# A change to a kernel

A Trainium2 kernel in raw Bass. Each change is traced through the code before it is run; then its result is given, and at the end why.

## The inputs

From the reference program:

~~~python
kernel_name = 'mk_conv_preact_d2_conv_nchw1024_r4_456f6f'
~~~

The reference program's inputs, by name, type and shape:

~~~text
x: float32 [16, 256, 32, 32]
L0_conv_W1: float32 [8, 16, 256]
L0_conv_b1: float32 [8, 16]
L0_conv_W2: float32 [8, 256, 16]
L0_conv_b2: float32 [8, 256]
L0_conv_Wg: float32 [8, 256]
L0_conv_bg: float32 [8]
L1_conv_in_proj_w: float32 [768, 256]
L1_conv_in_proj_b: float32 [768]
L1_conv_dw_w: float32 [256, 1, 3]
L1_conv_dw_b: float32 [256]
L1_conv_dbc_w: float32 [34, 256]
L1_conv_dbc_b: float32 [34]
L1_conv_A_log: float32 [2, 8]
L1_conv_Dparam: float32 [2]
L1_conv_mobius: float32 [2, 4]
L1_conv_out_proj_w: float32 [256, 256]
L1_conv_out_proj_b: float32 [256]
~~~

## The kernel

This version passes the check below. Parts that the changes do not touch are left out, as marked.

~~~python
import numpy as np
from contextlib import ExitStack
import concourse.bass as bass
from concourse import mybir
F32 = mybir.dt.float32
U32 = mybir.dt.uint32
ALU = mybir.AluOpType
ACT = mybir.ActivationFunctionType
AX = mybir.AxisListType
P = 128
B, C, IMG = 16, 256, 32
N = IMG * IMG
CT = C // P
H, S = 2, 8
E, R = 8, 16
NB = 2
PH = B // NB
NT = N // P
L = 16
CPT = P // L
NC = N // L
K1 = 1 + 2 * S
ROW = NB * (P + K1)
Q = NB * NT
HALF = 512
EPS = 1e-5
SEG, CUM, TOT = 0, Q * L, Q * L + Q
EEW = TOT + Q * CPT
# ... lines 29 to 36 left out
PRM_P, PRM_A, PRM_B, PRM_BIAS, PRM_W = 0, 2, 4, 6, 12
# ... lines 38 to 42 left out
    part = dict(
        ident=r == c, after=same & (r > c), upto=same & (r <= c), ones=np.ones((P, P)),
        group=((r // 8) == (c // 8)) / 8.0, before=c < r, notbefore=c >= r,
        fromstart=(r % L) <= c[:, :L], chunk=(r // L) == c[:, :CPT], causal=same & (c >= r),
        diag=(r % L) == c[:, :L],
        gridcol=np.concatenate([gx.reshape(NT, P).T, gy.reshape(NT, P).T], 1))
    table = np.concatenate([part[k].astype(np.float32) for k in CONST_WIDTHS], 1)
    return np.ascontiguousarray(table)
def build(nc, x_d, w1g_d, b1g_d, w2_d, b2_d, inw_d, inb_d, dww_d, dwb_d, dbcw_d, dbcb_d, alog_d,
          dpar_d, mob_d, outw_d, outb_d, const_d, out_d):
    with ExitStack() as ctx:
        def sb(name, width, dt=F32):
            return ctx.enter_context(nc.sbuf_tensor(name, [P, width], dt))
        def sem(name):
            return ctx.enter_context(nc.semaphore(name))
        def v(tensor, off, *dims, parts=P, p0=0):
            width = tensor.shape[1]
            assert off + sum(st_ * (n_ - 1) for st_, n_ in dims) < width if isinstance(off, int) else True, (tensor.name, off, dims)
            return bass.AP(tensor, p0 * width + off, [[width, parts]] + [list(d) for d in dims])
        xt_d = nc.dram_tensor("xt_scratch", [H * N, ROW], F32)
        yt_d = nc.dram_tensor("yt_scratch", [H * N, NB * P], F32)
        cd_d = nc.dram_tensor("cd_scratch", [H * N, S * NB], F32)
        cst = sb("cst", CONST_W)
        inw = sb("inw", CT * 3 * C)
        outw = sb("outw", CT * C)
        dbcw = sb("dbcw", CT * H * K1)
        small = sb("small", 96)
        xb = [sb("xb0", NB * CT * N), sb("xb1", NB * CT * N)]
        wsc = sb("wsc", NB * CT * 2 * C)
        xs = sb("xs", CT * (N + 2))
        xf = sb("xf", CT * N)
        stage = sb("stage", NT * H * ROW)
        xp = sb("xp", H * NT * ROW)
        crow = sb("crow", H * NT * L * S * NB)
        big = sb("big", S * EEW + S * Q * L)
# ... lines 78 to 86 left out
        ch = sb("ch", 4 * 2 * P)
        gt = sb("gt", NB * CT * N)
        rs = sb("rs", NB * CT * N)
        prm = sb("prm", B * PRM_W)
        pcur = sb("pcur", 2 * NB * PRM_W)
        idx = sb("idx", H * NT, U32)
        W_OFF = S * EEW
        INB, DWW, DWB, OUTB, DBCB, ANEG, DPAR, MOB = 0, 6, 12, 14, 16, 50, 66, 68
        pj = [ctx.enter_context(nc.psum_tensor(f"pj{i}", [P, HALF], F32)) for i in range(4)]
        tp = [ctx.enter_context(nc.psum_tensor(f"tp{i}", [P, HALF], F32)) for i in range(2)]
        sg = ctx.enter_context(nc.psum_tensor("sg", [P, HALF], F32))
        st = ctx.enter_context(nc.psum_tensor("st", [P, HALF], F32))
        def const(name, *dims, off=0, parts=P):
            width = CONST_WIDTHS[name]
            return v(cst, CONST_AT[name] + off, *(dims or ((1, width),)), parts=parts)
        weights_in = sem("weights_in")
        x_in = [[sem(f"x_in{par}{b}") for b in range(NB)] for par in range(2)]
        out_stored = [[sem(f"out_stored{par}{b}") for b in range(NB)] for par in range(2)]
# ... lines 105 to 112 stand in the diff
        setup_v = sem("setup_v")
        setup_a = sem("setup_a")
        setup_p = sem("setup_p")
        setup_g = sem("setup_g")
# ... lines 117 to 130 stand in the diff
        sp_a = sem("sp_a")
        r_ready = sem("r_ready")
        sg_full = sem("sg_full")
# ... lines 134 to 137 left out
        m_step = sem("m_step")
        mblk_ready = sem("mblk_ready")
        st_full = sem("st_full")
# ... lines 141 to 154 stand in the diff
            eng.wait_ge(semaphore, value)
        def first(i):
            return isinstance(i, int) and i == 0
        def last_phase(i):
            return isinstance(i, int) and i == PH - 1
# ... lines 160 to 165 left out
        def x_view(par, b, ct, off=0, n=N):
            return v(xb[par], (b * CT + ct) * N + off, (1, n))
        x_dram = x_d.rearrange("b (t p) n -> p b t n", p=P)
        out_dram = out_d.rearrange("b (t p) n -> p b t n", p=P)
        block = ctx.enter_context(nc.Block())
        @block.sync
        def _(sp):
            def bcast(src, n):
                return bass.AP(src.tensor, 0, [[0, P], [1, n]])
            def load_x(i, par, b):
                at = i * NB + b
# ... lines 177 to 195 left out
            sp.dma_start(v(xp, 272, (1, 136), parts=1), b1g_d).then_inc(weights_in, 16)
            sp.dma_start(v(xp, 408, (1, C)), w2_d).then_inc(weights_in, 16)
            sp.dma_start(v(xp, 664, (1, C), parts=E), b2_d).then_inc(weights_in, 16)
            for i in range(2, PH + 2):
                sp.wait_ge(stats_done, i - 1)
                sp.wait_ge(stats_done_a, i - 1)
                for b in range(NB):
                    load_x(i % PH, i % 2, b)
            def load_rows(i):
                sp.wait_ge(rows_scattered, 256 * (i + 1))
                if first(i):
                    sp.wait_ge(params_ready, 1)
                else:
# ... lines 209 to 239 stand in the diff
                cycle(t * 2 + 2, 0, t + 1, True)
            for i in range(PH - 3, PH):
                cycle(i, i % 2, i // 2, i < PH - 2)
            for par in range(2):
                for b in range(NB):
                    sp.wait_ge(out_stored[par][b], 16 * (PH // 2))
        @block.gpsimd
        def _(pool):
            pool.wait_ge(params_ready, 1)
            def hold(semaphore, value):
                if isinstance(value, int) and value <= 0:
# ... lines 251 to 275 stand in the diff
                        k = h * NT + nt
# ... lines 277 to 294 stand in the diff
                        last = nc.gpsimd.tensor_tensor(
                            v(big, W_OFF + (s * Q + b * NT) * L, (L, NT), (1, L)),
# ... lines 297 to 323 stand in the diff
            def did(ins):
                ins.then_inc(setup_a, 1)
            act.wait_ge(weights_in, 16 * 16)
            did(nc.scalar.activation(v(small, ANEG, (1, 16)), v(small, ANEG, (1, 16)), ACT.Exp))
            act.wait_ge(setup_v, V_MOB)
            did(nc.scalar.activation(v(small, MOB + 10, (1, 2)), v(small, MOB + 8, (1, 2)), ACT.Sqrt))
            act.wait_ge(setup_g, 1)
            for k in range(4):
                last = nc.scalar.copy(v(crow, k * HALF, (1, HALF)), pj[k][:, :])
            did(last)
            for i in range(PH):
                act.wait_ge(x_in[i % 2][1], 16 * (i // 2 + 1))
# ... lines 336 to 339 left out
                nc.scalar.activation(v(gt, N, (1, N)), src, ACT.Square, accum_out=v(rs, 408 + i, (1, 1))).then_inc(stats_done_a, 1)
# ... lines 341 to 343 left out
            did(nc.scalar.activation(v(bc8, 0, (1, E), parts=B), v(bc8, 0, (1, E), parts=B), ACT.Exp,
                                     bias=v(bc8, 140, (1, 1), parts=B), accum_out=v(bc8, 141, (1, 1), parts=B)))
            act.wait_ge(setup_p, P_EXPERT)
            did(nc.scalar.activation(v(dts, 96, (1, 32)), v(tp[1], 0, (1, 32)), ACT.Exp, scale=-1.0))
            act.wait_ge(setup_v, V_VAR2)
            did(nc.scalar.activation(v(dts, 0, (1, 32)), v(dts, 0, (1, 32)), ACT.Sqrt))
# ... lines 350 to 365 stand in the diff
                    nc.scalar.activation(v(xf, ot * N, (1, N)), v(xf, ot * N, (1, N)), ACT.Silu,
                                         bias=v(small, DWB + ot, (1, 1))).then_inc(xf_ready, 1)
            def softplus(i):
# ... lines 369 to 372 left out
            def decays(i, h):
                act.wait_ge(sg_full, i * H + h + 1)
                if h == 0:
                    wait(act, y_full, i * Y_U)
                else:
                    act.wait_ge(w_ready, i * H + h)
                    act.wait_ge(hs_ready, (i * H + h) * NB * S)
                for s in range(S):
# ... lines 381 to 417 stand in the diff
                        act.wait_ge(o_full, i * O_U + k + 1)
                        nc.scalar.activation(v(rs, (b * CT + ot) * N + nt * HALF, (1, HALF)), pj[k % 4][:, :], ACT.Silu,
                                             bias=v(small, OUTB + ot, (1, 1))).then_inc(o_drained, 1)
# ... lines 421 to 444 stand in the diff
            n = [0]
            def link(ins):
                n[0] += 1
# ... lines 448 to 510 left out
                nc.vector.scalar_tensor_tensor(v(mblk, 2 * (N - P), (1, P)), span(lo, hi), mine, const("before"), ALU.is_le, ALU.mult, accum_out=count(2))
# ... lines 512 to 527 left out
            U = CT * B
            MEAN, SQ, T = 1024, 1024 + U, 1024 + 2 * U
# ... lines 530 to 598 left out
            nc.vector.tensor_copy(per_image(PRM_B), v(dts, 192, (B, CT), (1, B)))
            dve.wait_ge(setup_p, 6)
            link(nc.vector.tensor_tensor(v(prm, PRM_BIAS, (1, 6), (PRM_W, B)), v(tp[1], 0, (B, 6), (1, B)),
                                         v(small, INB, (1, 6), (0, B)), ALU.add))
            nc.vector.memset(v(m16, 0, (1, 1)), 0.0).then_inc(params_ready, 1)
# ... lines 604 to 610 stand in the diff
            def convolve(i, b):
                for ot in range(CT):
                    step = (i * NB + b) * CT * 3 + ot * 3
                    dve.wait_ge(a_drained, i * A_U + b * 4 + ot * 2 + 2)
                    wait(dve, x_full, (i * NB + b) * NT)
                    dst = v(xf, ot * N, (1, N))
                    tap = lambda k: v(xs, ot * (N + 2) + k, (1, N))
                    wt = lambda k: v(small, DWW + ot * 3 + k, (1, 1))
                    nc.vector.tensor_scalar(dst, tap(0), wt(0), None, ALU.mult).then_inc(conv_step, 1)
# ... lines 620 to 635 stand in the diff
            def part(h, off):
                return h * NT * ROW + NB * P + off
            def softplus(i):
# ... lines 639 to 641 left out
                wait(dve, sg_full, i * H)
                for h in range(H):
                    raw = v(xp, part(h, 0), (1, NB), (ROW, NT))
                    last = nc.vector.scalar_tensor_tensor(v(dts, AXO + h * Q, (NT, NB), (1, NT)), raw, -1.0, raw, ALU.mult, ALU.max)
                last.then_inc(sp_v, 1)
                dve.wait_ge(sp_a, i * 2 + 1)
                nc.vector.tensor_scalar(d(WO), d(UO), 1.0, None, ALU.add).then_inc(sp_v, 1)
# ... lines 649 to 703 left out
            def token_weights(i, h):
# ... lines 705 to 707 left out
                nc.vector.tensor_tensor(W, W, v(bc8, DB, (1, S), (S, Q), (0, L)), ALU.mult).then_inc(m_step, 1)
                dve.wait_ge(m_step, ih * 3 + 1)
                nc.vector.tensor_reduce(m16[:, :], v(big, W_OFF, (1, Q * L), (Q * L, S)), AX.X, ALU.add).then_inc(m_step, 1)
                dve.wait_ge(m_step, ih * 3 + 2)
                nc.vector.scalar_tensor_tensor(v(m16, 0, (L, Q), (1, L)), const("diag", (0, Q), (1, L)),
                                               v(small, DPAR + h, (1, 1)), v(m16, 0, (L, Q), (1, L)),
                                               ALU.mult, ALU.add).then_inc(m_step, 1)
                dve.wait_ge(m_step, ih * 3 + 3)
# ... lines 716 to 740 stand in the diff
                    dve.wait_ge(o_drained, i * O_U + b * 4 + ot * 2 + 2)
                    nc.vector.tensor_tensor(x_view(par, b, ot), x_view(par, b, ot), v(rs, (b * CT + ot) * N, (1, N)),
                                            ALU.add).then_inc(out_ready, 1)
            def cycle(i, par, half):
                more = not last_phase(i)
# ... lines 746 to 777 stand in the diff
            U = CT * B
            MEAN, T = 1024, 1024 + 2 * U
            pe.wait_ge(weights_in, 16 * 16)
            pe.wait_ge(setup_v, V_DIAG)
            for k in range(4):
                last = nc.tensor.matmul(pj[k][:, :], const("ones"), v(big, k * HALF, (1, HALF)), start=True, stop=True)
            last.then_inc(setup_g, 1)
            pe.wait_ge(setup_v, V_STATS)
            nc.tensor.matmul(v(tp[0], 0, (1, 2 * U)), const("group"), v(rs, MEAN, (1, 2 * U)), start=True, stop=True).then_inc(setup_p, 1)
# ... lines 787 to 804 left out
            for ot in range(6):
                for ct in range(CT):
                    last = nc.tensor.matmul(v(tp[1], ot * B, (1, B)), v(inw, ct * 3 * C + ot * P, (1, P)),
# ... lines 808 to 810 left out
            def pj_slot(k, own, own_base, before):
                if k < 4:
                    if before:
                        wait(pe, before[0], before[1] - 3 + k)
                else:
                    pe.wait_ge(own, own_base + k - 3)
                return pj[k % 4]
            def tp_slot(k, own, own_base, before):
                if k < 2:
                    if before:
                        wait(pe, before[0], before[1] - 1 + k)
# ... lines 822 to 836 stand in the diff
                    o = tp_slot(nt, x_drained, i * X_U + b * NT, before)
                    tile = lambda ct: v(xf, ct * N + nt * P, (1, P))
                    for ct in range(CT):
                        nc.tensor.transpose(v(o, ct * P, (1, P)), tile(ct), const("ident"))
                    for ct in range(CT):
                        last = nc.tensor.matmul(v(o, 2 * P, (1, H * K1)), tile(ct), v(dbcw, ct * H * K1, (1, H * K1)),
                                                start=(ct == 0), stop=(ct == CT - 1))
                    last.then_inc(x_full, 1)
            def segments(i, h):
                wait(pe, ee_ready, i * H + h)
                nc.tensor.matmul(v(sg, SEG, (1, Q * L)), const("after"), v(rseg, h * Q * L, (1, Q * L)), start=True, stop=True)
# ... lines 848 to 852 left out
            def chunk_sums(i, h, b):
                wait(pe, hs_ready, ((i * H + h) * NB + b) * S)
                pe.wait_ge(blk_ready, (i * H + h) * 2 + 1)
                for g in range(NT):
                    last = nc.tensor.matmul(v(st, g * CPT * S, (1, CPT * S)), x_rows(h, b, g),
                                            v(bblk, (b * NT + g) * CPT * S, (1, CPT * S)), start=True, stop=True)
                last.then_inc(st_full, 1)
            def turn(i, h, k, before):
                b, gp = divmod(k, 4)
                o = tp_slot(k, t_drained, i * T_U + h * 8, before)
                if gp == 0:
                    pe.wait_ge(blk_ready, (i * H + h) * 2 + 2)
                    pe.wait_ge(hs_ready, ((i * H + h) * NB + b + 1) * S)
                nc.tensor.transpose(v(o, 0, (1, P)), v(cblk, (b * NT + 2 * gp) * CPT * S, (1, P)), const("ident"))
                nc.tensor.transpose(v(o, P, (1, P)), v(hs, (b * (NC + 1) + 2 * gp * CPT) * S, (1, P)), const("ident")).then_inc(t_full, 1)
            def result(i, h, k, before):
                b, gp = divmod(k, 4)
                u = h * 8 + k
                if gp == 0:
                    pj_slot(2 * b + 1, None, None, before)
                    pe.wait_ge(mblk_ready, i * H + h + 1)
                pe.wait_ge(t_drained, i * T_U + u + 1)
                for e in range(2):
                    g = 2 * gp + e
                    d = v(pj[2 * b + e], gp * P, (1, P))
                    nc.tensor.matmul(d, v(mblk, (b * NT + g) * P, (1, P)), x_rows(h, b, g), start=True, stop=False)
                    half_rows = dict(parts=64, p0=64 * e)
                    last = nc.tensor.matmul(d, v(ch, (u % CH) * 2 * P, (1, P), **half_rows),
# ... lines 881 to 906 stand in the diff
                    last.then_inc(y_full, 1)
            def output(i, before):
# ... lines 909 to 915 stand in the diff
                                                v(gt, (b * CT + h) * N + nt * HALF, (1, HALF)), start=(h == 0), stop=(h == CT - 1))
# ... lines 917 to 951 stand in the diff
V_STATS = 63
V_VAR1 = 67
# ... lines 954 to 979 left out
        inw=by_tile(w[L1 + "in_proj_w"].T),
# ... lines 981 to 1001 left out
~~~

## The check

Each version is built for the chip and then run in the instruction-level simulator with its race detector on. The run must end, and the outputs must be finite and agree with the reference within bounds. A version can fail by a data race, a semaphore race, a deadlock, NaN or inf, wrong values, a read of memory that it has not written, or a refusal by the build. The simulator fills memory that was never written with NaN and refuses most reads of bytes that still belong to an earlier tile. The race detector takes semaphore waits and drains, with what follows from them, as order. Queue order serves between TensorE's matmuls and transposes, except in the row-tile case below; on another engine it does not order a compute instruction's write after an earlier compute instruction's read, whatever the distance. It also counts as data races, when nothing orders them, two engines on one PSUM bank and 32-partition quadrant, reads included; two matmuls from different row tiles of one tiling mode into one bank and quadrant; and two Pool instructions in which different Q7 cores both read or both write the same 16 partitions, the cores being counted from each operand's start partition. A wait on an engine's compute instruction covers its earlier compute instructions. Most reads of SBUF or PSUM bytes last written under another tensor's name are refused, padding included.

## Change 1, to the kernel above

~~~diff
--- before.py
+++ after.py
@@ -105,8 +105,8 @@
         rows_scattered = sem("rows_scattered")
         rows_in = sem("rows_in")
         c_stored = sem("c_stored")
-        crow_in = sem("crow_in")
-        y_stored = sem("y_stored")
+        crow_in = [sem(f"crow_in{h}") for h in range(H)]
+        y_stored = [sem(f"y_stored{h}") for h in range(H)]
         y_gathered = sem("y_gathered")
         stats_done = sem("stats_done")
         stats_done_a = sem("stats_done_a")
@@ -117,14 +117,17 @@
         params_ready = sem("params_ready")
         pcur_ready = sem("pcur_ready")
         wa_ready = sem("wa_ready")
-        wc_ready = sem("wc_ready")
+        wg_ready = sem("wg_ready")
+        wr_ready = sem("wr_ready")
         a_full, a_drained = sem("a_full"), sem("a_drained")
         g_full, g_drained = sem("g_full"), sem("g_drained")
+        e_full, e_drained = sem("e_full"), sem("e_drained")
         o_full, o_drained = sem("o_full"), sem("o_drained")
         r_drained = sem("r_drained")
         x_full, x_drained = sem("x_full"), sem("x_drained")
         t_full, t_drained = sem("t_full"), sem("t_drained")
         y_full, y_drained = sem("y_full"), sem("y_drained")
+        stage_ready = sem("stage_ready")
         conv_step = sem("conv_step")
         xf_ready = sem("xf_ready")
         sp_v = sem("sp_v")
@@ -141,14 +144,14 @@
         hs_ready = sem("hs_ready")
         ch_used = sem("ch_used")
         g_ready = sem("g_ready")
-        z_half = sem("z_half")
         z_ready = sem("z_ready")
         x1_ready = sem("x1_ready")
         out_ready = sem("out_ready")
         pool_passed = sem("pool_passed")
-        A_U, R_U, G_U, O_U = NB * 4, H * NB * 2, NB * 8, NB * 4
+        A_U, R_U, G_U, E_U, O_U = NB * 4, H * NB * 2, NB * 4, NB * 4, NB * 4
         X_U, T_U, Y_U = NB * NT, H * NB * NT // 2, NB * H * 2
         CH = 4
+        AHEAD = 2
         def wait(eng, semaphore, value):
             if isinstance(value, int) and value <= 0:
                 return
@@ -209,31 +212,42 @@
                     sp.wait_ge(ch_used, T_U * i)
                 sp.dma_start(v(xp, 0, (ROW, H * NT), (1, ROW)),
                              bass.AP(xt_d, 0, [[ROW, P], [P * ROW, H * NT], [1, ROW]])).then_inc(rows_in, 16)
+            def store_c(i):
                 sp.wait_ge(rows_in, 16 * (i + 1))
                 sp.dma_start(bass.AP(cd_d, 0, [[S * NB, P], [P * S * NB, H * NT], [1, S * NB]]),
                              v(xp, NB * (P + 1 + S), (ROW, H * NT), (1, S * NB))).then_inc(c_stored, 16)
+            def load_c(i):
                 sp.wait_ge(c_stored, 16 * (i + 1))
-                for c in range(CPT):
-                    run = L * S * NB
-                    sp.dma_start(v(crow, 0, (run, H * NT), (1, run), parts=L, p0=c * L),
-                                 bass.AP(cd_d, c * run, [[0, L], [CPT * run, H * NT], [1, run]])).then_inc(crow_in, 16)
+                run = L * S * NB
+                for h in range(H):
+                    for c in range(CPT):
+                        sp.dma_start(v(crow, h * NT * run, (run, NT), (1, run), parts=L, p0=c * L),
+                                     bass.AP(cd_d, (h * NT * CPT + c) * run, [[0, L], [CPT * run, NT], [1, run]])).then_inc(crow_in[h], 16)
+            def store_out(i, par, b):
+                sp.wait_ge(out_ready, (i * NB + b + 1) * CT)
+                at = i * NB + b
+                dst = out_dram[:, at:at + 1] if isinstance(at, int) else out_dram[:, bass.ds(at, 1)]
+                sp.dma_start(dst, v(xb[par], b * CT * N, (CT * N, 1), (N, CT), (1, N))).then_inc(out_stored[par][b], 16)
             def cycle(i, par, half, more):
                 for h in range(H):
                     sp.wait_ge(r_drained, i * R_U + (h + 1) * 4)
                     sp.dma_start(bass.AP(yt_d, h * N * NB * P, [[NB * P, P], [P * NB * P, NT], [1, NB * P]]),
-                                 v(rs, h * NT * NB * P, (NB * P, NT), (1, NB * P))).then_inc(y_stored, 16)
+                                 v(rs, h * NT * NB * P, (NB * P, NT), (1, NB * P))).then_inc(y_stored[h], 16)
                 if not last_phase(i):
                     load_rows(i + 1)
-                for b in range(NB):
-                    sp.wait_ge(out_ready, (i * NB + b + 1) * CT)
-                    at = i * NB + b
-                    dst = out_dram[:, at:at + 1] if isinstance(at, int) else out_dram[:, bass.ds(at, 1)]
-                    sp.dma_start(dst, v(xb[par], b * CT * N, (CT * N, 1), (N, CT), (1, N))).then_inc(out_stored[par][b], 16)
+                store_out(i, par, 0)
+                if not last_phase(i):
+                    store_c(i + 1)
+                store_out(i, par, 1)
+                if not last_phase(i):
+                    load_c(i + 1)
                 if more:
                     for b in range(NB):
                         sp.wait_ge(out_stored[par][b], 16 * (half + 1))
                         load_x(i + 2, par, b)
             load_rows(0)
+            store_c(0)
+            load_c(0)
             cycle(0, 0, 0, True)
             with sp.Fori(0, (PH - 4) // 2) as t:
                 cycle(t * 2 + 1, 1, t, True)
@@ -251,25 +265,26 @@
                     return
                 pool.wait_ge(semaphore, value)
                 pool.sem_inc(pool_passed, 1)
-            def scaled(i, par, b, col, n, ready):
+            def scaled(par, b, slot, col, ready):
                 for ct in range(CT):
-                    last = nc.gpsimd.tensor_scalar(v(wsc, (b * CT + ct) * 2 * C, (1, n)), v(inw, ct * 3 * C + col, (1, n)),
+                    last = nc.gpsimd.tensor_scalar(v(wsc, (b * CT + ct) * 2 * C + slot * C, (1, C)), v(inw, ct * 3 * C + col, (1, C)),
                                                    v(pcur, (par * NB + b) * PRM_W + PRM_P + ct, (1, 1)), 0.0,
                                                    ALU.mult, ALU.add)
                 last.then_inc(ready, 1)
-            def weights_a(i, par):
-                hold(pcur_ready, i + 1)
+            def weights_x(i, par, b):
                 if not first(i):
-                    hold(g_full, G_U * (i - 1))
+                    hold(g_full, (i - 1) * G_U + (b + 1) * 4)
+                scaled(par, b, 0, 0, wa_ready)
+            def weights_gate(i, par, b):
+                hold(a_full, i * A_U + (b + 1) * 4)
+                scaled(par, b, 0, 2 * C, wg_ready)
+            def weights_residual(i, par):
+                hold(e_full, i * E_U)
                 for b in range(NB):
-                    scaled(i, par, b, 0, C, wa_ready)
-            def weights_g(i, par):
-                hold(a_full, A_U * (PH if last_phase(i) else i + 2))
-                for b in range(NB):
-                    scaled(i, par, b, C, 2 * C, wc_ready)
-            def scatter(i):
-                for nt in range(NT):
-                    hold(x_drained, i * X_U + NT + nt + 1)
+                    scaled(par, b, 1, C, wr_ready)
+            def scatter(i, tiles):
+                for nt in tiles:
+                    hold(stage_ready, i * NT + nt + 1)
                     if nt == 0:
                         hold(rows_in, 16 * i)
                     for h in range(H):
@@ -277,18 +292,19 @@
                         pool.indirect_dma_start(
                             out=xt_d.ap(), out_offset=bass.IndirectOffsetOnAxis(ap=idx[:, k:k + 1], axis=0),
                             in_=v(stage, (nt * H + h) * ROW, (1, ROW)), in_offset=None).then_inc(rows_scattered, 16)
-            def gather(i):
-                hold(y_stored, 32 * (i + 1))
-                hold(mblk_ready, H * (i + 1))
-                hold(hs_ready, H * NB * S * (i + 1))
-                for h in range(H):
-                    for nt in range(NT):
-                        k = h * NT + nt
-                        pool.indirect_dma_start(
-                            out=v(big, k * NB * P, (1, NB * P)), out_offset=None, in_=yt_d.ap(),
-                            in_offset=bass.IndirectOffsetOnAxis(ap=idx[:, k:k + 1], axis=0)).then_inc(y_gathered, 16)
+            def gather(i, h):
+                hold(y_stored[h], 16 * (i + 1))
+                if h == 0:
+                    hold(mblk_ready, H * (i + 1))
+                    hold(hs_ready, H * NB * S * (i + 1))
+                for nt in range(NT):
+                    k = h * NT + nt
+                    pool.indirect_dma_start(
+                        out=v(big, k * NB * P, (1, NB * P)), out_offset=None, in_=yt_d.ap()[0:(h + 1) * N],
+                        in_offset=bass.IndirectOffsetOnAxis(ap=idx[:, k:k + 1], axis=0)).then_inc(y_gathered, 16)
             def weigh(i, h):
                 hold(ee_ready, i * H + h + 1)
+                hold(crow_in[h], 16 * CPT * (i + 1))
                 hold(m_step, (i * H + h) * 3)
                 for s in range(S):
                     for b in range(NB):
@@ -297,27 +313,42 @@
                             v(big, s * EEW + SEG + b * NT * L, (L, NT), (1, L)),
                             v(crow, h * NT * L * S * NB + s * NB + b, (L * S * NB, NT), (S * NB, L)), ALU.mult)
                 last.then_inc(w_ready, 1)
-            def residual(i, par):
-                for b in range(NB):
-                    hold(g_full, i * G_U + (b + 1) * 8)
-                    for ct in range(CT):
-                        o = (par * NB + b) * PRM_W
-                        last = nc.gpsimd.tensor_scalar(x_view(par, b, ct), x_view(par, b, ct), v(pcur, o + PRM_A + ct, (1, 1)),
-                                                       v(pcur, o + PRM_B + ct, (1, 1)), ALU.mult, ALU.add)
-                    last.then_inc(x1_ready, 1)
+            def residual(i, par, b):
+                hold(e_full, i * E_U + 6 + 2 * b)
+                for ct in range(CT):
+                    o = (par * NB + b) * PRM_W
+                    last = nc.gpsimd.tensor_scalar(x_view(par, b, ct), x_view(par, b, ct), v(pcur, o + PRM_A + ct, (1, 1)),
+                                                   v(pcur, o + PRM_B + ct, (1, 1)), ALU.mult, ALU.add)
+                last.then_inc(x1_ready, 1)
             def cycle(i, par, half):
-                if not last_phase(i):
-                    weights_a(i + 1, 1 - par)
-                hold(crow_in, 16 * CPT * (i + 1))
+                more = not last_phase(i)
+                if more:
+                    hold(pcur_ready, i + 2)
+                    weights_x(i + 1, 1 - par, 0)
                 weigh(i, 0)
+                if more:
+                    weights_x(i + 1, 1 - par, 1)
+                weights_residual(i, par)
                 weigh(i, 1)
-                weights_g(i, par)
-                if not last_phase(i):
-                    scatter(i + 1)
-                gather(i)
-                residual(i, par)
-            weights_a(0, 0)
-            scatter(0)
+                if more:
+                    weights_gate(i + 1, 1 - par, 0)
+                    weights_gate(i + 1, 1 - par, 1)
+                gather(i, 0)
+                if more:
+                    scatter(i + 1, range(0, 2))
+                gather(i, 1)
+                if more:
+                    scatter(i + 1, range(2, 6))
+                residual(i, par, 0)
+                if more:
+                    scatter(i + 1, range(6, NT))
+                residual(i, par, 1)
+            hold(pcur_ready, 1)
+            for b in range(NB):
+                weights_x(0, 0, b)
+            for b in range(NB):
+                weights_gate(0, 0, b)
+            scatter(0, range(NT))
             phases(pool, cycle)
         @block.scalar
         def _(act):
@@ -350,16 +381,15 @@
             act.wait_ge(params_ready, 1)
             def bias(par, b, ot):
                 return v(pcur, (par * NB + b) * PRM_W + PRM_BIAS + ot, (1, 1))
-            def project(i, par, b):
+            def project(i, par, b, ot):
                 act.wait_ge(pcur_ready, i + 1)
-                for ot in range(CT):
-                    if b or not first(i):
-                        act.wait_ge(conv_step, (i * NB + b - 1) * CT * 3 + (ot + 1) * 3)
-                    for nt in range(2):
-                        k = b * 4 + ot * 2 + nt
-                        act.wait_ge(a_full, i * A_U + k + 1)
-                        nc.scalar.activation(v(xs, ot * (N + 2) + 1 + nt * HALF, (1, HALF)), pj[k % 4][:, :], ACT.Silu,
-                                             bias=bias(par, b, ot)).then_inc(a_drained, 1)
+                if b or not first(i):
+                    act.wait_ge(conv_step, (i * NB + b - 1) * CT * 3 + (ot + 1) * 3)
+                for nt in range(2):
+                    k = b * 4 + ot * 2 + nt
+                    act.wait_ge(a_full, i * A_U + k + 1)
+                    nc.scalar.activation(v(xs, ot * (N + 2) + 1 + nt * HALF, (1, HALF)), pj[k % 4][:, :], ACT.Silu,
+                                         bias=bias(par, b, ot)).then_inc(a_drained, 1)
             def convolved(i, b):
                 for ot in range(CT):
                     act.wait_ge(conv_step, (i * NB + b) * CT * 3 + (ot + 1) * 3)
@@ -381,37 +411,58 @@
                     last = nc.scalar.activation(v(big, s * EEW, (1, EEW)), v(sg, 0, (1, EEW)), ACT.Exp,
                                                 scale=v(small, ANEG + h * S + s, (1, 1)))
                 last.then_inc(ee_ready, 1)
+            def rows_out(i, b):
+                if b == 0:
+                    wait(act, rows_scattered, 256 * i)
+                for nt in range(NT):
+                    act.wait_ge(x_full, i * X_U + b * NT + nt + 1)
+                    o = nt * H * ROW
+                    nc.scalar.copy(v(stage, o + b * P, (ROW, H), (1, P)), v(tp[nt % 2], 0, (P, H), (1, P)))
+                    nc.scalar.copy(v(stage, o + NB * P + b, (ROW, H), (NB, K1)),
+                                   v(tp[nt % 2], 2 * P, (K1, H), (1, K1))).then_inc(x_drained, 1)
+            def turned(i, h, ks):
+                for k in ks:
+                    u = h * 8 + k
+                    act.wait_ge(t_full, i * T_U + u + 1)
+                    wait(act, ch_used, i * T_U + u + 1 - CH)
+                    nc.scalar.copy(v(ch, (u % CH) * 2 * P, (1, 2 * P)), v(tp[u % 2], 0, (1, 2 * P))).then_inc(t_drained, 1)
+            def result(i, h, b):
+                if h == 0 and b == 0:
+                    wait(act, out_ready, i * NB * CT)
+                act.wait_ge(ch_used, i * T_U + (h * NB + b) * 4 + 4)
+                for e in range(2):
+                    k = (h * NB + b) * 2 + e
+                    nc.scalar.copy(v(rs, (h * NT + e) * NB * P + b * P, (2 * NB * P, 4), (1, P)),
+                                   v(pj[k % 4], 0, (P, 4), (1, P))).then_inc(r_drained, 1)
             def results(i, h):
-                if h == 0:
-                    wait(act, out_ready, i * NB * CT)
+                turned(i, h, range(0, 4 + AHEAD))
+                result(i, h, 0)
+                turned(i, h, range(4 + AHEAD, 8))
+                result(i, h, 1)
+            def gate(i, par, units):
+                for k in units:
+                    b, ct, nt = k // 4, k // 2 % 2, k % 2
+                    if k == 0:
+                        wait(act, o_full, i * O_U)
+                    act.wait_ge(g_full, i * G_U + k + 1)
+                    nc.scalar.activation(v(gt, (b * CT + ct) * N + nt * HALF, (1, HALF)), pj[k % 4][:, :], ACT.Silu,
+                                         bias=bias(par, b, 4 + ct)).then_inc(g_drained, 1)
+            def gate_again(i):
                 for b in range(NB):
-                    act.wait_ge(ch_used, i * T_U + (h * NB + b) * 4 + 4)
-                    for e in range(2):
-                        k = (h * NB + b) * 2 + e
-                        nc.scalar.copy(v(rs, (h * NT + e) * NB * P + b * P, (2 * NB * P, 4), (1, P)),
-                                       v(pj[k % 4], 0, (P, 4), (1, P))).then_inc(r_drained, 1)
-            def gate_and_residual(i, par, b):
-                if b == 0:
-                    wait(act, o_full, i * O_U)
-                for ct in range(CT):
-                    for nt in range(2):
-                        k = b * 8 + ct * 2 + nt
-                        act.wait_ge(g_full, i * G_U + k + 1)
-                        nc.scalar.activation(v(gt, (b * CT + ct) * N + nt * HALF, (1, HALF)), pj[k % 4][:, :], ACT.Silu,
-                                             bias=bias(par, b, 4 + ct)).then_inc(g_drained, 1)
-                    act.wait_ge(g_drained, i * G_U + b * 8 + ct * 2 + 2)
-                    g = v(gt, (b * CT + ct) * N, (1, N))
-                    nc.scalar.activation(g, g, ACT.Silu).then_inc(g_ready, 1)
-                if b == 0:
-                    act.wait_ge(y_stored, 32 * (i + 1))
-                for ct in range(CT):
-                    for nt in range(2):
-                        k = b * 8 + 4 + ct * 2 + nt
-                        act.wait_ge(g_full, i * G_U + k + 1)
-                        nc.scalar.activation(v(rs, (b * CT + ct) * N + nt * HALF, (1, HALF)), pj[k % 4][:, :], ACT.Silu,
-                                             bias=bias(par, b, 2 + ct)).then_inc(g_drained, 1)
+                    for ct in range(CT):
+                        act.wait_ge(g_drained, i * G_U + b * 4 + ct * 2 + 2)
+                        g = v(gt, (b * CT + ct) * N, (1, N))
+                        nc.scalar.activation(g, g, ACT.Silu).then_inc(g_ready, 1)
+            def residual(i, par):
+                for h in range(H):
+                    act.wait_ge(y_stored[h], 16 * (i + 1))
+                for k in range(E_U):
+                    ct, b, nt = k // 4, k // 2 % 2, k % 2
+                    act.wait_ge(e_full, i * E_U + k + 1)
+                    nc.scalar.activation(v(rs, (b * CT + ct) * N + nt * HALF, (1, HALF)), pj[k % 4][:, :], ACT.Silu,
+                                         bias=bias(par, b, 2 + ct)).then_inc(e_drained, 1)
             def output(i, b):
-                act.wait_ge(z_ready, (i * NB + b + 1) * 4)
+                act.wait_ge(z_ready, i * 4 + 3 + b)
                 for ot in range(CT):
                     for nt in range(2):
                         k = b * 4 + ot * 2 + nt
@@ -421,24 +472,33 @@
             def cycle(i, par, half):
                 more = not last_phase(i)
                 softplus(i)
-                if more:
-                    project(i + 1, 1 - par, 0)
+                gate(i, par, range(0, 2))
                 decays(i, 0)
+                gate(i, par, range(2, 8))
+                if more:
+                    project(i + 1, 1 - par, 0, 0)
+                decays(i, 1)
+                if more:
+                    project(i + 1, 1 - par, 0, 1)
+                results(i, 0)
                 if more:
                     convolved(i + 1, 0)
-                    project(i + 1, 1 - par, 1)
-                decays(i, 1)
-                results(i, 0)
+                    for ot in range(CT):
+                        project(i + 1, 1 - par, 1, ot)
+                    rows_out(i + 1, 0)
+                gate_again(i)
+                results(i, 1)
                 if more:
                     convolved(i + 1, 1)
-                results(i, 1)
-                for b in range(NB):
-                    gate_and_residual(i, par, b)
+                    rows_out(i + 1, 1)
+                residual(i, par)
                 for b in range(NB):
                     output(i, b)
             for b in range(NB):
-                project(0, 0, b)
+                for ot in range(CT):
+                    project(0, 0, b, ot)
                 convolved(0, b)
+                rows_out(0, b)
             phases(act, cycle)
         @block.vector
         def _(dve):
@@ -604,7 +664,7 @@
             def take_params(i, par):
                 if not (isinstance(i, int) and i < 2):
                     dve.wait_ge(x1_ready, (i - 1) * NB)
-                    dve.wait_ge(g_drained, (i - 1) * G_U)
+                    dve.wait_ge(e_drained, (i - 1) * E_U)
                 src = (v(prm, i * NB * PRM_W, (1, NB * PRM_W)) if isinstance(i, int)
                        else prm[:, bass.ds(i * (NB * PRM_W), NB * PRM_W)])
                 nc.vector.tensor_copy(v(pcur, par * NB * PRM_W, (1, NB * PRM_W)), src).then_inc(pcur_ready, 1)
@@ -620,16 +680,11 @@
                     for k in (1, 2):
                         dve.wait_ge(conv_step, step + k)
                         nc.vector.scalar_tensor_tensor(dst, tap(k), wt(k), dst, ALU.mult, ALU.add).then_inc(conv_step, 1)
-            def rows_out(i, b):
-                if b == 0:
-                    wait(dve, rows_scattered, 256 * i)
+            def add_bias(i):
                 for nt in range(NT):
-                    k = b * NT + nt
-                    dve.wait_ge(x_full, i * X_U + k + 1)
-                    o = nt * H * ROW
-                    nc.vector.tensor_copy(v(stage, o + b * P, (ROW, H), (1, P)), v(tp[k % 2], 0, (P, H), (1, P)))
-                    nc.vector.tensor_tensor(v(stage, o + NB * P + b, (ROW, H), (NB, K1)), v(tp[k % 2], 2 * P, (K1, H), (1, K1)),
-                                            v(small, DBCB, (K1, H), (1, K1)), ALU.add).then_inc(x_drained, 1)
+                    dve.wait_ge(x_drained, i * X_U + NT + nt + 1)
+                    d = v(stage, nt * H * ROW + NB * P, (ROW, H), (NB, K1), (1, NB))
+                    nc.vector.tensor_tensor(d, d, v(small, DBCB, (K1, H), (1, K1), (0, NB)), ALU.add).then_inc(stage_ready, 1)
             HQ = H * Q
             AXO, UO, WO, LO, MO, DO = 0, 32, 64, 96, 128, 192
             DB, DBE, CS = 0, Q * S, 2 * Q * S
@@ -716,25 +771,20 @@
                 wait(dve, ch_used, ih * 8)
                 nc.vector.tensor_tensor(v(mblk, 0, (P, Q), (L, CPT), (1, L)), v(m16, 0, (L, Q), (0, CPT), (1, L)),
                                         const("causal", (0, Q), (L, CPT), (1, L)), ALU.mult).then_inc(mblk_ready, 1)
-            def turned(i, h):
-                for k in range(8):
-                    u = h * 8 + k
-                    dve.wait_ge(t_full, i * T_U + u + 1)
-                    wait(dve, ch_used, i * T_U + u + 1 - CH)
-                    nc.vector.tensor_copy(v(ch, (u % CH) * 2 * P, (1, 2 * P)), v(tp[u % 2], 0, (1, 2 * P))).then_inc(t_drained, 1)
-            def gated(i, b):
-                for h in range(H):
+            def gated(i, h):
+                for b in range(NB):
                     dve.wait_ge(g_ready, (i * NB + b) * CT + h + 1)
+                    o = (b * CT + h) * N
                     for nq in range(2):
-                        k = (b * H + h) * 2 + nq
+                        k = (h * NB + b) * 2 + nq
                         dve.wait_ge(y_full, i * Y_U + k + 1)
-                        o = (b * CT + h) * N + nq * HALF
-                        nc.vector.tensor_tensor(v(gt, o, (1, HALF)), v(tp[k % 2], 0, (1, HALF)), v(gt, o, (1, HALF)),
-                                                ALU.mult).then_inc(y_drained, 1)
-                        dve.wait_ge(y_drained, i * Y_U + k + 1)
-                        dve.wait_ge(g_drained, i * G_U + b * 8 + 4 + h * 2 + nq + 1)
-                        nc.vector.tensor_tensor(v(gt, o, (1, HALF)), v(gt, o, (1, HALF)), v(rs, o, (1, HALF)),
-                                                ALU.add).then_inc(z_ready, 1)
+                        half_gate = v(gt, o + nq * HALF, (1, HALF))
+                        nc.vector.tensor_tensor(half_gate, v(tp[k % 2], 0, (1, HALF)), half_gate, ALU.mult).then_inc(y_drained, 1)
+                for b in range(NB):
+                    o = (b * CT + h) * N
+                    dve.wait_ge(y_drained, i * Y_U + h * 4 + b * 2 + 2)
+                    dve.wait_ge(e_drained, i * E_U + h * 4 + b * 2 + 2)
+                    nc.vector.tensor_tensor(v(gt, o, (1, N)), v(gt, o, (1, N)), v(rs, o, (1, N)), ALU.add).then_inc(z_ready, 1)
             def output(i, par, b):
                 dve.wait_ge(x1_ready, i * NB + b + 1)
                 for ot in range(CT):
@@ -746,32 +796,27 @@
                 if more:
                     take_params(i + 1, 1 - par)
                 softplus(i)
-                if more:
-                    convolve(i + 1, 0)
                 factors(i, 0)
                 scans(i, 0, 0)
                 scans(i, 0, 1)
                 token_weights(i, 0)
                 if more:
-                    rows_out(i + 1, 0)
-                turned(i, 0)
-                if more:
-                    convolve(i + 1, 1)
+                    convolve(i + 1, 0)
                 factors(i, 1)
                 scans(i, 1, 0)
                 scans(i, 1, 1)
                 token_weights(i, 1)
                 if more:
-                    rows_out(i + 1, 1)
-                turned(i, 1)
-                gated(i, 0)
-                gated(i, 1)
-                output(i, par, 0)
-                output(i, par, 1)
+                    convolve(i + 1, 1)
+                    add_bias(i + 1)
+                for h in range(H):
+                    gated(i, h)
+                for b in range(NB):
+                    output(i, par, b)
             take_params(0, 0)
             for b in range(NB):
                 convolve(0, b)
-                rows_out(0, b)
+            add_bias(0)
             phases(dve, cycle)
         @block.tensor
         def _(pe):
@@ -822,15 +867,18 @@
                 else:
                     pe.wait_ge(own, own_base + k - 1)
                 return tp[k % 2]
-            def project(i, par, half, b, before):
-                pe.wait_ge(x_in[par][b], 16 * (PH // 2 + half + 1))
-                pe.wait_ge(wa_ready, i * NB + b + 1)
-                for k in range(4):
+            def part(o, par, b, slot, ot, nt):
+                for ct in range(CT):
+                    last = nc.tensor.matmul(o[:, :], v(wsc, (b * CT + ct) * 2 * C + slot * C + ot * P, (1, P)),
+                                            x_view(par, b, ct, nt * HALF, HALF), start=(ct == 0), stop=(ct == CT - 1))
+                return last
+            def project(i, par, half, b, before, units=range(4)):
+                for k in units:
+                    if k == 0:
+                        pe.wait_ge(x_in[par][b], 16 * (PH // 2 + half + 1))
+                        pe.wait_ge(wa_ready, i * NB + b + 1)
                     o = pj_slot(k, a_drained, i * A_U + b * 4, before)
-                    for ct in range(CT):
-                        last = nc.tensor.matmul(o[:, :], v(wsc, (b * CT + ct) * 2 * C + (k // 2) * P, (1, P)),
-                                                x_view(par, b, ct, (k % 2) * HALF, HALF), start=(ct == 0), stop=(ct == CT - 1))
-                    last.then_inc(a_full, 1)
+                    part(o, par, b, 0, k // 2, k % 2).then_inc(a_full, 1)
             def rows(i, b, before):
                 pe.wait_ge(xf_ready, (i * NB + b + 1) * CT)
                 for nt in range(NT):
@@ -881,26 +929,28 @@
                                             v(ch, (u % CH) * 2 * P + P, (1, P), **half_rows), start=False, stop=True)
                 last.then_inc(ch_used, 1)
             def results(i, h, before_t, before_r):
-                ahead = 2
-                for k in range(ahead):
+                for k in range(AHEAD):
                     turn(i, h, k, before_t)
                 for k in range(8):
-                    if k + ahead < 8:
-                        turn(i, h, k + ahead, before_t)
+                    if k + AHEAD < 8:
+                        turn(i, h, k + AHEAD, before_t)
                     result(i, h, k, before_r)
-            def gate_and_residual(i, par, b, before):
-                pe.wait_ge(wc_ready, i * NB + b + 1)
-                for k in range(8):
-                    ot = (k // 2 + 2) % 4
-                    o = pj_slot(k if b == 0 else k + 8, g_drained, i * G_U, before)
-                    for ct in range(CT):
-                        last = nc.tensor.matmul(o[:, :], v(wsc, (b * CT + ct) * 2 * C + ot * P, (1, P)),
-                                                x_view(par, b, ct, (k % 2) * HALF, HALF), start=(ct == 0), stop=(ct == CT - 1))
-                    last.then_inc(g_full, 1)
-            def turn_back(i, before):
-                pe.wait_ge(y_gathered, 256 * (i + 1))
-                for k in range(Y_U):
-                    b, h, nq = k // 4, k // 2 % 2, k % 2
+            def gate(i, par, units, before):
+                for k in units:
+                    b = k // 4
+                    if k % 4 == 0:
+                        pe.wait_ge(wg_ready, i * NB + b + 1)
+                    o = pj_slot(k, g_drained, i * G_U, before)
+                    part(o, par, b, 0, k // 2 % 2, k % 2).then_inc(g_full, 1)
+            def residual(i, par, before):
+                pe.wait_ge(wr_ready, (i + 1) * NB)
+                for k in range(E_U):
+                    o = pj_slot(k, e_drained, i * E_U, before)
+                    part(o, par, k // 2 % 2, 1, k // 4, k % 2).then_inc(e_full, 1)
+            def turn_back(i, h, before):
+                pe.wait_ge(y_gathered, 256 * i + 128 * (h + 1))
+                for k in range(h * 4, h * 4 + 4):
+                    b, nq = k // 2 % 2, k % 2
                     o = tp_slot(k, y_drained, i * Y_U, before)
                     for e in range(4):
                         last = nc.tensor.transpose(v(o, e * P, (1, P)), v(big, (h * NT + nq * 4 + e) * NB * P + b * P, (1, P)), const("ident"))
@@ -909,7 +959,7 @@
                 for k in range(O_U):
                     b, ot, nt = k // 4, k // 2 % 2, k % 2
                     if k % 4 == 0:
-                        pe.wait_ge(z_ready, (i * NB + b + 1) * 4)
+                        pe.wait_ge(z_ready, i * 4 + 3 + b)
                     o = pj_slot(k, o_drained, i * O_U, before)
                     for h in range(CT):
                         last = nc.tensor.matmul(o[:, :], v(outw, h * C + ot * P, (1, P)),
@@ -917,35 +967,45 @@
                     last.then_inc(o_full, 1)
             def cycle(i, par, half):
                 more = not last_phase(i)
-                next_half = half + par
-                before_a = (a_drained, A_U) if first(i) else (o_drained, i * O_U)
-                a_all = (a_drained, (i + 2) * A_U)
-                before_x = (x_drained, X_U) if first(i) else (y_drained, i * Y_U)
-                if more:
-                    project(i + 1, 1 - par, next_half, 0, before_a)
+                nxt = (i + 1, 1 - par, half + par)
+                before_g = (a_drained, A_U) if first(i) else (o_drained, i * O_U)
+                before_t = (x_drained, X_U) if first(i) else (y_drained, i * Y_U)
+                g_all = (g_drained, (i + 1) * G_U)
+                gate(i, par, range(0, 2), before_g)
                 pe.wait_ge(r_ready, i * 2 + 2)
                 segments(i, 0)
-                if more:
-                    project(i + 1, 1 - par, next_half, 1, (a_drained, (i + 1) * A_U + 4))
+                gate(i, par, range(2, 5), before_g)
                 chunk_sums(i, 0, 0)
                 segments(i, 1)
+                gate(i, par, range(5, 7), before_g)
                 chunk_sums(i, 0, 1)
-                if more:
-                    rows(i + 1, 0, before_x)
-                results(i, 0, (x_drained, (i + 1) * X_U + NT) if more else (y_drained, i * Y_U),
-                        a_all if more else (o_drained, i * O_U))
+                gate(i, par, range(7, 8), before_g)
+                if more:
+                    project(*nxt, 0, g_all)
+                results(i, 0, before_t, (a_drained, (i + 1) * A_U + 4) if more else g_all)
+                r_half = (r_drained, i * R_U + 4)
+                if more:
+                    project(*nxt, 1, r_half, range(0, 2))
                 chunk_sums(i, 1, 0)
+                if more:
+                    project(*nxt, 1, r_half, range(2, 4))
                 chunk_sums(i, 1, 1)
-                if more:
-                    rows(i + 1, 1, (t_drained, i * T_U + 8))
-                results(i, 1, (x_drained, (i + 2) * X_U) if more else (t_drained, i * T_U + 8), (r_drained, i * R_U + 4))
-                gate_and_residual(i, par, 0, (r_drained, (i + 1) * R_U))
-                gate_and_residual(i, par, 1, None)
-                turn_back(i, (t_drained, (i + 1) * T_U))
-                output(i, (g_drained, (i + 1) * G_U))
+                t_half = (t_drained, i * T_U + 8)
+                if more:
+                    rows(i + 1, 0, t_half)
+                results(i, 1, (x_drained, (i + 1) * X_U + NT) if more else t_half,
+                        (a_drained, (i + 2) * A_U) if more else r_half)
+                t_all = (t_drained, (i + 1) * T_U)
+                if more:
+                    rows(i + 1, 1, t_all)
+                before_y = (x_drained, (i + 2) * X_U) if more else t_all
+                turn_back(i, 0, before_y)
+                residual(i, par, (r_drained, (i + 1) * R_U))
+                turn_back(i, 1, None)
+                output(i, (e_drained, (i + 1) * E_U))
             project(0, 0, 0, 0, None)
+            rows(0, 0, None)
             project(0, 0, 0, 1, (a_drained, 4))
-            rows(0, 0, None)
             rows(0, 1, (x_drained, NT))
             phases(pe, cycle)
 V_MOB = 6
~~~

### Trace

1. The hunks in order.
- Semaphores: `crow_in` and `y_stored` become one per h. `wc_ready` splits into `wg_ready`/`wr_ready`; `e_full`, `e_drained` and `stage_ready` are new; `z_half` goes. `G_U` becomes 8, `E_U` is 8, `AHEAD` is 2. `y_gathered` stays a single semaphore.
- SP: `store_c`, `load_c` and `store_out` are separated, and `crow` loads go per h.
- Pool: `wsc` slot 0 holds x weights, then gate weights; slot 1 holds residual weights. Scatter is in pieces, gather is per h, residual is per b.
- ACT: takes over `rows_out` (`tp` to `stage`) and `turned` (`tp` to `ch`), and splits gate, second Silu and residual.
- DVE: `add_bias` on `stage`, `gated` by h, and a new cycle order without `turned`.
- PE: gate, project, rows, turn_back and residual are reordered over `pj` and `tp`.

2. Is `wsc` slot 0 overwritten while read? `weights_x(1,b)` holds `g_full` at 4 and 8, the ends of gate units 0..3 and 4..7. `weights_gate(1,b)` holds `a_full` at 12 and 16, the ends of the projections. For phase 0 the gate holds are 4 and 8. Slot 1 in phase i waits for `e_full` 8i. These counts close it.

3. PSUM `pj`. In phase 1 gate unit 0 waits for `o_drained` 8-3=5 and unit 4 for `g_drained` 8+1. Project b0 waits for `g_drained` 16-3+k. Result h0 waits for `a_drained` 20-2 for banks 0,1 and 20 for banks 2,3. Project b1 waits for `r_drained` 8+4-3+k. Result h1 waits for all of `a_drained` 24. Residual waits for `r_drained` 16-3+k, and output for `e_drained` 16-3+k. Phase 7 uses `g_all` and `r_half` where projections are absent; `g_all`-2 covers units 4,5 in banks 0,1. No bank conflict appears.

4. PSUM `tp`. The order is turns h0, rows b0, turns h1, rows b1, turn-backs. Rows b0 starts after `t_drained` 16i+7 and +8; turns h1 after `x_drained` through 16(i+1)+8; rows b1 after `t_drained` 16(i+1); turn-back after `x_drained` 16(i+2). `turn_back(i,1,None)` begins at k=4, so it uses its own `y_drained` waits. The two-bank parity matches on both sides.

5. Can ACT's turning stall PE? PE issues turns 0..5 before it ends result 3. ACT drains 0..5, with `ch_used` at least 2 before unit 5, then takes result b0 at `ch_used` 4. PE's turn 6 needs `t_drained` 5, already given. ACT then drains 6 and 7. No cycle.

6. The new `stage` order: ACT writes both b, and `add_bias` waits for `x_drained` 16i+8+nt+1, covering b0 and b1 of that tile. Its operand is `(ROW,2),(2,17),(1,2)`, with bias `(17,2),(1,17),(0,2)`, matching shapes in SBUF. Scatter waits for `stage_ready` 8i+nt+1. Refill waits for `rows_scattered` 256i. Every new reader has its producer.

7. `gated`: k runs h, b, nq on PE and DVE alike. `e_drained` 8i+4h+2b+2 agrees with PE's `k // 4, k // 2 % 2`. Increments to `z_ready` come as h0b0, h0b1, h1b0, h1b1, so 4i+3+b covers both h of b. `g_ready` is incremented in b, ct order and waited as `(i*NB+b)*CT+h+1`. Residual overwrites `rs` only after both `y_stored`. These close.

8. `crow` and `cd_d`: `load_c(i+1)` follows `out_ready`, which follows `x1_ready` on Pool after both `weigh` calls. `store_c(i+1)` follows `store_out(i,par,0)`, whose chain includes `crow_in` of phase i. The per-h waits of 16*8*(i+1) are complete counts for their own semaphore. The splits of `crow_in` and `y_stored` hold.

9. Gather counts. Pool issues eight DMAs for h0 and eight for h1, all ending `.then_inc(y_gathered, 16)`. PE now does `pe.wait_ge(y_gathered, 256 * i + 128 * (h + 1))`. In phase 0, h0 waits for 128, which must mean that the eight h0 DMAs landed. Does anything hold the h1 gather until h0 has landed?

10. `gather(i,1)` waits only for `y_stored[1]` at 16(i+1), which comes from SP after `r_drained` 8(i+1). That chain goes through results h1 and never through `y_gathered`. The intervening `scatter(i+1, range(0, 2))` waits for `stage_ready`, produced by DVE before `gated`, also independent of `y_gathered`; in the last phase there is no scatter between them. So all sixteen gathers can be in flight at once.

11. The Trainium skill's DMA page states that DMAs of one queue are not ordered in completion, and that two in flight on one semaphore can fill each other's count. An h1 DMA's increments can therefore help reach 128 while an h0 tile of `big` is still unwritten. PE's transpose then reads `big` at `(0*8+nq*4+e)*256`. The old code waited only for the total, 256(i+1), so it had no such ambiguity. In phase 3 the wait is 896 with increments running towards 1024: the same. The h1 wait at 256(i+1) is a full total.

12. Another removed wait: DVE's `turned(i,0)` held `t_full` before `factors(i,1)` rewrote `cblk`. The printed cycle no longer gives that order. Scans' use of `hs` would be covered if they wait on `st_full`, but the bodies of `factors` and `scans` are left out, so whether `cblk` has its own wait cannot be settled.

13. Semaphore cycles: Pool's scatter pieces need `rows_out(i+1,1)` on ACT and PE rows b1, both before turn-back. `weights_gate(i+1,1)` needs project b1, ahead of results h1. ACT residual needs `y_stored`, fed by its own earlier drains. No deadlock appears.

14. The firm finding is the partial wait on `y_gathered`, present in every phase: different DMAs' increments can meet it. The `cblk` order is a secondary data-race risk that rests on unseen lines. The forecast is a semaphore race, with a data race on `big` or `cblk` as the nearest alternative.

Verdict before the run: it fails with a semaphore race (chance of passing: 13 in 100).

### Result

The version failed with a semaphore race.

~~~text
SemaphoreRace: PE (I-4431) waits for semaphore $116 y_gathered >= 128, which can be met by Pool (I-564) (incremented it to 16), Pool (I-567) (incremented it to 32), Pool (I-570) (incremented it to 48), Pool (I-573) (incremented it to 64), Pool (I-576) (incremented it to 80), Pool (I-579) (incremented it to 96), Pool (I-582) (incremented it to 112), Pool (I-585) (incremented it to 128) and also by Pool (I-608) (incremented it to 144), Pool (I-611) (incremented it to 160), Pool (I-614) (incremented it to 176), Pool (I-617) (incremented it to 192), Pool (I-620) (incremented it to 208), Pool (I-623) (incremented it to 224), Pool (I-626) (incremented it to 240), Pool (I-629) (incremented it to 256): on hardware the wait may pass after either.
~~~

## Trying a fix

Step 11 found this. PE (I-4431) waits for `y_gathered` >= 128; I-564 to I-585 are the eight `gather(0, 0)` copies, I-608 to I-629 those of `gather(0, 1)`. Each h needs its own semaphore, as `y_stored` has, with 128 per phase; this keeps the two gathers overlapping.

~~~diff
--- before.py
+++ after.py
@@ -108,5 +108,5 @@
         crow_in = [sem(f"crow_in{h}") for h in range(H)]
         y_stored = [sem(f"y_stored{h}") for h in range(H)]
-        y_gathered = sem("y_gathered")
+        y_gathered = [sem(f"y_gathered{h}") for h in range(H)]
         stats_done = sem("stats_done")
         stats_done_a = sem("stats_done_a")
@@ -302,5 +302,5 @@
                     pool.indirect_dma_start(
                         out=v(big, k * NB * P, (1, NB * P)), out_offset=None, in_=yt_d.ap()[0:(h + 1) * N],
-                        in_offset=bass.IndirectOffsetOnAxis(ap=idx[:, k:k + 1], axis=0)).then_inc(y_gathered, 16)
+                        in_offset=bass.IndirectOffsetOnAxis(ap=idx[:, k:k + 1], axis=0)).then_inc(y_gathered[h], 16)
             def weigh(i, h):
                 hold(ee_ready, i * H + h + 1)
@@ -949,5 +949,5 @@
                     part(o, par, k // 2 % 2, 1, k // 4, k % 2).then_inc(e_full, 1)
             def turn_back(i, h, before):
-                pe.wait_ge(y_gathered, 256 * i + 128 * (h + 1))
+                pe.wait_ge(y_gathered[h], 128 * (i + 1))
                 for k in range(h * 4, h * 4 + 4):
                     b, nq = k // 2 % 2, k % 2
~~~

Each phase adds 8*16 = 128 to `y_gathered[h]`, so 128 * (i + 1) is a full total. The next phase's gathers follow `r_drained`, and so PE's earlier turn-backs. The printed lines show no other user of the name, though a left-out one would break the build. The larger risk is the `cblk` order of step 12: the removed `turned` no longer holds DVE before `factors(i, 1)`, whose body is not printed. Chance of passing: 72 in 100.

The patched version passed the check.

The run confirms the cure: each PE wait now asks for the full total of its own semaphore. The pass also shows that no left-out line broke on the new list, and that the `cblk` order raises no race in the check. It does not show which left-out line, if any, protects `cblk`, and the patched version was not run on a chip. Nothing is given up except one more semaphore: the two gathers may still overlap.

## Why change 1 failed

The deciding rule is in the message and in the Trainium skill's DMA page: DMA engines finish independently, so two DMAs in flight on one semaphore can satisfy a wait early. Before the change PE waited once for all 256 of a phase, and no increment beyond that total could come before the wait had passed. With the wait split, a chip could read stale rows of `big`; that harm was not run.

The trace in hindsight. The forecast of a semaphore race was right, and steps 9 to 11 decided it. Step 3 misstates one count: "Result h1 waits for all of `a_drained` 24". With `pj_slot(2 * b + 1, ...)`, b = 0 waits for 24 - 2 = 22 and b = 1 for 24; 22 already frees banks 0 and 1, so the conclusion stands. Step 12 rested on the left-out bodies of `factors` and `scans`. The patched version keeps that order with `turned` off DVE, and the checker finds no race on `cblk` there.

To carry over. When one bulk wait on DMAs is split into partial waits, check whether the later DMAs can be issued before the earlier ones have landed. If they can, give each group of DMAs its own semaphore, or hold the later group until the earlier one has landed.
